# A change to a kernel

A Trainium2 kernel in Tile. Each change is traced through the code before it is run; then its result is given, and at the end why.

## The inputs

From the reference program:

~~~python
kernel_name = 'mk_recurrent_d2_jaxref_r8_4ca49e'
~~~

The reference program's inputs, by name, type and shape:

~~~text
L0_attn_x: float32 [2, 1024, 256]
L0_attn_W_Q: float32 [256, 256]
L0_attn_W_K: float32 [128, 256]
L0_attn_W_V: float32 [128, 256]
L0_attn_W_O: float32 [256, 256]
L0_ffn_lut: float32 [16]
L0_ffn_gate_idx: int32 [688, 256]
L0_ffn_up_idx: int32 [688, 256]
L0_ffn_down_idx: int32 [256, 688]
L1_attn_Wx: float32 [256, 256]
L1_attn_Ww: float32 [256, 256]
L1_attn_bw: float32 [256]
L1_attn_Wk: float32 [256, 256]
L1_attn_Wv: float32 [256, 256]
L1_attn_Wr: float32 [256, 256]
L1_attn_Wout: float32 [256, 256]
L1_attn_gamma: float32 [256]
L1_attn_beta: float32 [256]
L1_ffn_gate_w: float32 [8, 256]
L1_ffn_expert_gate: float32 [8, 176, 256]
L1_ffn_expert_up: float32 [8, 176, 256]
L1_ffn_expert_down: float32 [8, 256, 176]
L1_ffn_shared_gate: float32 [352, 256]
L1_ffn_shared_up: float32 [352, 256]
L1_ffn_shared_down: float32 [256, 352]
~~~

## The kernel

This version passes the check below. Parts that the changes do not touch are left out, as marked.

~~~python
import math
from contextlib import ExitStack
import numpy as np
import concourse.bass as bass
import concourse.tile as tile
from concourse import mybir
from concourse.bass import ts
from concourse._compat import with_exitstack
F32 = mybir.dt.float32
I32 = mybir.dt.int32
AF = mybir.ActivationFunctionType
ALU = mybir.AluOpType
AX = mybir.AxisListType
P = 128
B = 2
S = 1024
NT = B * S
NTC = NT // P
CPB = S // P
E = 256
KC = E // P
NBLK = NT // 512
BC = 512 // P
EPS = 1e-5
HD = 16
KV = 8
SLOT = 32
NQT = 4
HS = 24
INTER = 688
LUT = 16
F0 = [(i * P, min(P, INTER - i * P)) for i in range((INTER + P - 1) // P)]
NF0 = len(F0)
WLUT = 2 * KC * INTER + NF0 * E
NLEV = 7
HALF = P // 2
NH = 64
NE = 8
EI = 176
EH = EI // 2
SH_CH = 2 * EI
FS = [(i * P, min(P, SH_CH - i * P)) for i in range((SH_CH + P - 1) // P)]
NFS = len(FS)
NTILE = (2 * NT + NE * (P - 1)) // P
C_ID = 0
C_BEF = P
C_COL = 2 * P
C_TOK = 3 * P
C_TIL = C_TOK + NTC
# ... lines 50 to 53 left out
):
    with ExitStack() as st:
        att = st.enter_context(tc.tile_pool(name="att", bufs=1))
        att2 = st.enter_context(tc.tile_pool(name="att2", bufs=2))
        psum = bass.MemoryType.PSUM
        one = st.enter_context(tc.tile_pool(name="one", bufs=3, space=psum))
        ctxp = st.enter_context(tc.tile_pool(name="ctxp", bufs=1, space=psum))
        def bank(name):
            return one.tile([P, 512], F32, tag="one", name=name)
# ... lines 63 to 86 left out
        def stats(b, lo):
            mv = att.tile([P, BC, 2], F32, name=f"mv_a{b}_{lo}")
            for k in range(BC):
                bst = att2.tile([P, 6], F32, tag="bst", name=f"bst_a{b}_{lo + k}", bufs=4)
                nc.vector.bn_stats(bst, xs[:, b * CPB + lo + k, :])
                nc.vector.bn_aggr(mv[:, k, :], bst)
            rstd = att.tile([P, BC], F32, name=f"rstd_a{b}_{lo}")
            nc.scalar.activation(rstd, mv[:, :, 1], AF.Sqrt, bias=epst)
            nc.vector.reciprocal(rstd, rstd)
            for k in range(BC):
                mvs[b, lo + k] = mv[:, k, 0:1]
                rstds[b, lo + k] = rstd[:, k : k + 1]
# ... lines 99 to 101 left out
            xn = small.tile([P, E], F32, tag="xn", name=f"xn0_{t}", bufs=4)
# ... lines 103 to 161 left out
        LSTEP = WLUT // 8
        codes = {}
        def decode(piece, j):
            at = slice(piece * LSTEP, (piece + 1) * LSTEP)
            if j == 0:
                codes[piece] = att2.tile([P, LSTEP], I32, tag="idx", name=f"idx_{piece}")
                nc.sync.dma_start(codes[piece], idx_d[:, at])
            dst = wlut[:, at]
            if j:
                dst = att2.tile([P, LSTEP], F32, tag="pick", name=f"pick_{piece}_{j}", bufs=1)
            nc.gpsimd.tensor_scalar(
                dst, codes[piece], float(j), lut[:, j : j + 1], ALU.is_equal, ALU.mult
            )
            if j:
# ... lines 176 to 182 stand in the diff
            for c in range(BC):
                nc.tensor.transpose(ps[:, ts(c, P)], qns[b][:, T, BC * h + c], ident)
            qT = att2.tile([P, 512], F32, tag=tag, name=f"{tag}_{g}_{h}")
            nc.scalar.copy(qT, ps)
            qTs[tag, g, h] = qT
        def largest(n, pair, apart=False):
            g, u = divmod(n, 16)
            b, T = divmod(g, NQT)
            c, half = divmod(u, 2)
            if (g, c) not in tops:
                tops[g, c] = att2.tile([P, 2, 4], F32, tag="top", name=f"top_{g}_{c}", bufs=4)
# ... lines 194 to 199 left out
            for k in range(2):
                i = 2 * pair + k
                at = slice(SLOT * i, SLOT * (i + 1))
# ... lines 203 to 237 left out
        def gather(n):
# ... lines 239 to 244 left out
            if k == 0:
                cxs[g, h] = ctxp.tile([P, 512], F32, tag="cx", name=f"cx_{g}_{h}")
# ... lines 247 to 259 left out
        def divide(g, h):
            b, T = divmod(g, NQT)
            if b not in ctxs:
                ctxs[b] = att.tile([P, CPB, E], F32, tag="ctx", name=f"ctx_{b}")
            ps = bank(f"ctp_{g}_{h}")
            ct = cts.pop((g, h))
            for c in range(BC):
                nc.tensor.transpose(ps[:, ts(c, P)], ct[:, ts(c, P)], ident)
            psv = ps.rearrange("p (c i d) -> p c i d", c=BC, i=4)
            rd = att2.tile([P, BC, 4, 1], F32, tag="rd", name=f"rd_{g}_{h}")
            nc.vector.reciprocal(rd, psv[:, :, :, HD : HD + 1])
            nc.vector.tensor_tensor(
                ctxs[b][:, ts(h, BC), ts(T, 4 * HD)].rearrange("p c (i d) -> p c i d", i=4),
                psv[:, :, :, 0:HD],
# ... lines 274 to 286 stand in the diff
                    po[:, 0:E], cT[:, kc, :], wo[:, kc, :], start=(kc == 0), stop=(kc == KC - 1)
                )
            nc.scalar.copy(s_sb[:, t, :], po[:, 0:E])
        stats(0, 0)
        for c in range(BC):
            norm(0, c)
        turn_x(0, 0)
        stats(0, BC)
# ... lines 295 to 310 left out
        fill, proj = [], []
# ... lines 312 to 323 left out
        def top(pair, apart=False):
# ... lines 325 to 331 left out
            "g01 w20 w21 m1 g31 w23 w22 m0 g11 w02 w33 m0 g20 w31 w00 m1 m1 w01 w30 w11 m1 w10"
            " w03 m0 w12 m0 w13 w32"
        ).split()
        PERIODS = UNITS // 4
        beside = None
# ... lines 337 to 343 stand in the diff
                elif op[0] == "m":
                    top(int(op[1]))
                elif op[0] == "g":
                    gather(4 * (r - int(op[2])) + int(op[1]))
                if op == "m1" and q == 15:
                    for _ in range(4):
                        if decodes:
# ... lines 351 to 359 stand in the diff
            if half < 2 * GROUPS:
# ... lines 361 to 374 stand in the diff
                if f:
                    f.pop(0)()
@with_exitstack
def two_layer_kernel(
    ctx: ExitStack,
    tc: tile.TileContext,
    x_d,
    wqkv_d,
    wo_d,
# ... lines 384 to 389 stand in the diff
    gate_d,
    wgu_d,
    wd_d,
    wgs_d,
    wds_d,
    cst_d,
    msk_d,
    out_d,
):
    nc = tc.nc
    ctx.enter_context(tc.manual_schedule())
    pers = ctx.enter_context(tc.tile_pool(name="pers", bufs=1))
    small = ctx.enter_context(tc.tile_pool(name="small", bufs=2))
# ... lines 403 to 405 left out
    def bank1(name):
        return acc.tile([P, 512], F32, tag="acc", name=name)
    xs = pers.tile([P, NTC, E], F32, name="xs")
# ... lines 409 to 413 left out
    ident = cst[:, C_ID : C_ID + P]
    before = cst[:, C_BEF : C_BEF + P]
    cols = cst[:, C_COL : C_COL + P]
    tokid = cst[:, C_TOK : C_TOK + NTC]
    firsts = cst[:, C_TIL : C_TIL + NTILE + 1]
# ... lines 419 to 421 left out
    xnT = pers.tile([P, KC, NT], F32, name="xnT")
    s_sb = pers.tile([P, NTC, E], F32, name="s_sb")
# ... lines 424 to 428 left out
        ps = bank2(name)
        for kc in range(KC):
# ... lines 431 to 433 left out
    def merge(*streams):
        order = sorted(
            ((k + 0.5) / len(st), i, k) for i, st in enumerate(streams) for k in range(len(st))
        )
        for _, i, k in order:
            streams[i][k]()
    big = ctx.enter_context(tc.tile_pool(name="big", bufs=2, space=bass.MemoryType.PSUM))
    ffw = ctx.enter_context(ExitStack())
    wpool = ffw.enter_context(tc.tile_pool(name="ffw", bufs=1, side="right"))
# ... lines 443 to 445 left out
    wd0 = wlut[:, 2 * KC * INTER :].rearrange("p (k f) -> p k f", k=NF0)
    hT0 = {}
    def gate_up0(n, f, which):
        if f == 0 and which == 0:
            hT0[n] = pool0[0].tile([P, NF0, 512], F32, tag="hT", name=f"h0_{n}")
        lo, sz = F0[f]
        if which == 0:
            hT0["ps"] = bank2(f"gu0_{n}_{f}")
        ps = hT0["ps"]
        w = (wg0, wu0)[which]
        for kc in range(KC):
            nc.tensor.matmul(
                ps[:sz, which, :],
                w[:, kc, lo : lo + sz],
                xnT[:, kc, ts(n, 512)],
                start=(kc == 0),
                stop=(kc == KC - 1),
            )
        if which == 1:
# ... lines 465 to 474 stand in the diff
            lambda n=n, f=f, w=w: gate_up0(n, f, w)
# ... lines 476 to 525 stand in the diff
            st = small.tile([P, 6], F32, tag="bst", name=f"bst_{name}_{k}", bufs=4)
            nc.vector.bn_stats(st, src)
            nc.vector.bn_aggr(mv[:, k, :], st)
        sd = small.tile([P, BC], F32, tag="sd", name=f"sd_{name}")
        nc.scalar.activation(sd, mv[:, :, 1], AF.Sqrt, bias=epst)
# ... lines 531 to 538 stand in the diff
            xn = small.tile([P, E], F32, tag="xn", name=f"xn1_{t}", bufs=4)
            normalize(xn, xs[:, t, :], mv[:, k, 0:1], rstd[:, k : k + 1])
            nc.sync.dma_start(xn_h[ts(t, P), :], xn)
            rows.append(xn)
        xrows[n] = rows
        mv2, _, rstd2 = stats(rows, f"c{n}")
        mean = moe.tile([P, BC], F32, name=f"mean2_{n}")
        nc.vector.tensor_tensor(mean, mv2[:, :, 0], sd, ALU.mult)
        nc.vector.tensor_tensor(mean, mean, mv[:, :, 0], ALU.add)
        scale = moe.tile([P, BC], F32, name=f"scale2_{n}")
        nc.vector.tensor_tensor(scale, rstd, rstd2, ALU.mult)
        means2[n], scales2[n] = mean, scale
    def turn1(n):
        ps = transpose_block(xrows.pop(n), f"x1Tp_{n}")
        nc.scalar.copy(xnT[:, :, ts(n, 512)], ps)
    def logits(n):
        ps = bank1(f"logits_{n}")
        psv = ps[:, 0 : BC * NE].rearrange("p (t e) -> p t e", e=NE)
        for k in range(BC):
            for kc in range(KC):
                nc.tensor.matmul(
                    psv[:, k, :],
                    xnT[:, kc, ts(n * BC + k, P)],
                    gate[:, kc, :],
                    start=(kc == 0),
                    stop=(kc == KC - 1),
                )
        nc.vector.tensor_copy(pl[:, ts(n, BC), :], psv)
# ... lines 567 to 601 stand in the diff
            for kc in range(KC):
                nc.tensor.matmul(
                    ps[:sz, which, :],
                    wgs[:, kc, which * SH_CH + lo : which * SH_CH + lo + sz],
                    xnT[:, kc, ts(n, 512)],
                    start=(kc == 0),
                    stop=(kc == KC - 1),
# ... lines 609 to 772 stand in the diff
        xg = mt.tile([P, E], F32, tag="xg", name=f"xg_{i}", bufs=3)
        nc.gpsimd.indirect_dma_start(
            out=xg[:],
            out_offset=None,
            in_=xn_h[:, :],
            in_offset=bass.IndirectOffsetOnAxis(ap=who[:, i : i + 1], axis=0),
        )
        tiles["x", i] = xg
    def turn_x(i):
        ps = bank1(f"xgT_{i}")
        xg = tiles.pop(("x", i))
        for kc in range(KC):
# ... lines 785 to 788 left out
    def gate_up(i):
        e = nc.tensor.value_load(what[0:1, i : i + 1], min_val=0, max_val=NE - 1)
        tiles["e", i] = e
        ps = bank1(f"gue_{i}")
        xT = tiles.pop(("xT", i))
        for kc in range(KC):
# ... lines 795 to 801 left out
        sg = mt.tile([P, EI], F32, tag="sge", name=f"sge_{i}")
        nc.scalar.activation(sg, ps[:, 0:EI], AF.Silu)
        nc.vector.tensor_tensor(sg, sg, ps[:, EI : 2 * EI], ALU.mult)
        tiles["h", i] = sg
    def turn_h(i):
        ps = bank1(f"hgT_{i}")
        h = tiles.pop(("h", i))
# ... lines 809 to 815 stand in the diff
        e, hT = tiles.pop(("e", i)), tiles.pop(("hT", i))
        for k in range(2):
            nc.tensor.matmul(
                ps[:, 0:E],
                hT[:, k, :],
                wd[:, k, bass.ds(e * E, E)],
# ... lines 822 to 827 left out
    def experts():
        steps = []
# ... lines 830 to 836 left out
        return steps
    def collect(t):
        for k in range(2):
            yk = mt.tile([P, E], F32, tag=f"yk{k}", name=f"yk_{t}_{k}", bufs=YB)
            nc.gpsimd.indirect_dma_start(
                out=yk[:],
                out_offset=None,
                in_=y_h[:, :],
# ... lines 845 to 891 stand in the diff
        rows = []
        for k in range(BC):
            t = n * BC + k
            x2 = small.tile([P, E], F32, tag="xn", name=f"x2_{t}", bufs=4)
            normalize(x2, xs[:, t, :], means2[n][:, k : k + 1], scales2[n][:, k : k + 1])
            rows.append(x2)
        B_[n, "rows"] = rows
    def turn2(n):
# ... lines 900 to 916 stand in the diff
                nc.tensor.matmul(
                    pp[:, m, :],
                    wt[:, kc, ts(m, P)],
                    B_[n, "x"][:, kc, :],
                    start=(kc == 0),
                    stop=(kc == KC - 1),
                )
        bufs = 2 if what_ == "k" else 1
        dst = rec.tile([P, KC, 512], F32, tag=f"{what_}T", name=f"{what_}T_{n}", bufs=bufs)
        if what_ == "a":
            for m in range(KC):
                nc.scalar.activation(
                    dst[:, m, :], pp[:, m, :], AF.Sigmoid, bias=nbw[:, m : m + 1], scale=-1.0
                )
        elif what_ == "r":
            nc.scalar.activation(dst, pp, AF.Sigmoid)
        else:
            nc.scalar.copy(dst, pp)
        B_[n, what_] = dst
    def values(n, k):
        if k == 0:
            B_[n, "v"] = rec2.tile([P, BC, E], F32, tag="v", name=f"v_{n}")
        pp = bank1(f"vp_{n}_{k}")
        ppv = pp.rearrange("p (k d) -> p k d", k=2)
        for k2 in range(2):
            for kc in range(KC):
# ... lines 943 to 949 stand in the diff
        nc.scalar.copy(B_[n, "v"][:, k : k + 2, :], ppv)
    def inputs(n):
        return (
            [lambda: rows2(n), lambda: turn2(n)]
            + [lambda q=q: project(n, q) for q in "ark"]
            + [lambda k=k: values(n, k) for k in range(0, BC, 2)]
        )
    def diagonal(n, m):
        if m == 0:
            for par in range(2):
                at = half(par)
                nc.vector.tensor_tensor(rd[at, par], B_[n, "r"][at], B_[n, "a"][at], ALU.mult)
        ps = bank2(f"dia_{n}_{m}")
        psv = ps.rearrange("p a (c s) -> p a c s", c=BC)
        for c in range(BC):
            for par in range(2):
                at = half(par)
# ... lines 967 to 979 left out
    def level(n, lev):
# ... lines 981 to 989 left out
        ps = bank2(f"lev_{n}_{lev}")
        psv = ps.rearrange("p h (c a s) -> p (h c) a s", c=BC, a=2)
# ... lines 992 to 1005 left out
        for par in range(2):
            nc.vector.tensor_tensor(
                rv[:, par, :, 1, :],
                rv[:, par, :, 1, :],
                dec[:, :, 0:1].to_broadcast([P, q, m]),
                ALU.mult,
            )
        nc.vector.tensor_tensor(
# ... lines 1014 to 1019 stand in the diff
            .rearrange("p (n s) -> p n s", s=m)
            .unsqueeze(1)
            .to_broadcast([P, 16, nb, m]),
            ps.rearrange("p h (q n s) -> p (h q) n s", n=nb, s=m),
# ... lines 1024 to 1062 left out
    def reads(n):
        v = B_[n, "v"]
        py = bank2(f"y_{n}")
        pyv = py.rearrange("p m (c s) -> p m c s", c=BC)
        for c in range(BC):
# ... lines 1068 to 1077 left out
            for m in range(KC):
                for par in range(2):
                    at = half(par)
# ... lines 1081 to 1087 left out
        yT = rec.tile([P, KC, 512], F32, tag="yT", name=f"yT_{n}")
        nc.scalar.copy(yT, py)
        B_[n, "y"] = yT
    def result(n, k):
        po = bank1(f"s1_{n}_{k}")
        pov = po.rearrange("p (k d) -> p k d", k=2)
        for k2 in range(2):
            for m in range(KC):
# ... lines 1096 to 1102 stand in the diff
        nc.scalar.copy(s_sb[:, n * BC + k : n * BC + k + 2, :], pov)
    def recur(n):
        return (
            [lambda m=m: diagonal(n, m) for m in range(KC)]
            + [lambda lev=lev: level(n, lev) for lev in range(NLEV)]
# ... lines 1108 to 1144 stand in the diff
def _qkv_rows():
    q = np.empty((2, 2 * KV, 8), np.int64)
    k = np.empty((2, KV, 8), np.int64)
    for half in range(2):
        for dd in range(8):
            d = 8 * half + dd
            for hs in range(2 * KV):
                T, i = divmod(hs, 4)
# ... lines 1153 to 1158 left out
def _constants():
    f = np.float32
    pos = np.arange(S, dtype=f)
# ... lines 1162 to 1171 left out
    msk = np.zeros((P, NLEV, HALF), np.int32)
# ... lines 1173 to 1177 left out
def _arrays(i):
# ... lines 1179 to 1185 left out
    wo = _chunks(i["L0_attn_W_O"][:, rows].T, KC)
    down0 = np.zeros((NF0 * P, E), i["L0_ffn_down_idx"].dtype)
    down0[:INTER] = i["L0_ffn_down_idx"].T
    idx = np.concatenate(
        [
            _chunks(i["L0_ffn_gate_idx"].T, KC).reshape(P, -1),
            _chunks(i["L0_ffn_up_idx"].T, KC).reshape(P, -1),
            _chunks(down0, NF0).reshape(P, -1),
# ... lines 1194 to 1202 stand in the diff
    ds = np.zeros((NFS * P, E), np.float32)
    ds[:SH_CH] = i["L1_ffn_shared_down"].T
    down = i["L1_ffn_expert_down"].reshape(NE, E, 2, EH).transpose(3, 2, 0, 1)
    rope, cst, msk = _constants()
    arrays = {
        "x": i["L0_attn_x"].reshape(NT, E),
        "wqkv": _chunks(wqkv, KC),
        "wo": wo,
# ... lines 1211 to 1216 stand in the diff
        "gate": _chunks(i["L1_ffn_gate_w"].T, KC),
        "wgu": _chunks(gu.reshape(NE * 2 * EI, E).T, KC),
        "wd": down.reshape(EH, 2, NE * E),
        "wgs": _chunks(gs.T, KC),
        "wds": _chunks(ds, NFS),
        "cst": cst,
        "msk": msk,
    }
    return {f"in_{n}": np.ascontiguousarray(a) for n, a in arrays.items()}
def kernel(**inputs):
# ... lines 1227 to 1230 left out
    args = [
        nc.dram_tensor(n, a.shape, mybir.dt.from_np(a.dtype), kind="ExternalInput").ap()
# ... lines 1233 to 1239 left out
~~~

## The check

Each version is built for the chip and then run in the instruction-level simulator with its race detector on. The run must end, and the outputs must be finite and agree with the reference within bounds. A version can fail by a data race, a semaphore race, a deadlock, NaN or inf, wrong values, a read of memory that it has not written, or a refusal by the build. The simulator fills memory that was never written with NaN and refuses most reads of bytes that still belong to an earlier tile. Tile gives a tile its slot at its first write; tiles of one tag take their slots in the order in which the code first writes them, while other ready work may be reordered; a deadlock over slots is found when the kernel is built.

## Change 1, to the kernel above

~~~diff
--- before.py
+++ after.py
@@ -176,7 +176,12 @@
                 nc.gpsimd.tensor_tensor(wlut[:, at], wlut[:, at], dst, ALU.add)
         GROUPS = B * NQT
         UNITS = 16 * GROUPS
-        qTs, tops, es, cxs, cts, ctxs = {}, {}, {}, {}, {}, {}
+        qTs, tops, es, cxs, cts, ctxs, cTs = {}, {}, {}, {}, {}, {}, {}
+        def projections(b):
+            return [lambda: turn_c(b, 0)] + [
+                lambda c=c: (turn_c(b, c + 1) if c + 1 < CPB else None, project(b, c))
+                for c in range(CPB)
+            ]
         def turn_q(g, h, tag):
             b, T = divmod(g, NQT)
             ps = bank(f"{tag}p_{g}_{h}")
@@ -274,13 +279,17 @@
                 rd.to_broadcast([P, BC, 4, HD]),
                 ALU.mult,
             )
-        def project(b, c):
+        def turn_c(b, c):
             t = b * CPB + c
             ps = bank(f"cTp_{t}")
             for kc in range(KC):
                 nc.tensor.transpose(ps[:, ts(kc, P)], ctxs[b][:, c, ts(kc, P)], ident)
             cT = att2.tile([P, KC, P], F32, tag="cT", name=f"cT_{t}")
             nc.scalar.copy(cT, ps[:, 0:E].rearrange("p (k s) -> p k s", k=KC))
+            cTs[t] = cT
+        def project(b, c):
+            t = b * CPB + c
+            cT = cTs.pop(t)
             po = bank(f"so_{t}")
             for kc in range(KC):
                 nc.tensor.matmul(
@@ -337,7 +346,7 @@
         for r in range(PERIODS + 1):
             last = r == PERIODS
             if not ahead[1] and beside is None:
-                beside = tail()
+                beside = tail(bank)
             for q, op in enumerate(ORDER):
                 if op[0] == "w" and not last:
                     weigh(4 * r + int(op[1]), int(op[2]))
@@ -351,9 +360,8 @@
                             decode(*decodes.pop(0))
                     if fill:
                         fill.pop(0)()
-                    for f in proj[:2]:
-                        f()
-                    del proj[:2]
+                if proj and q in (3, 8, 14, 20):
+                    proj.pop(0)()
                 if beside and q in (2, 6, 11, 15, 20, 24):
                     beside.pop(0)()
             half = (r + 1) // 2 if r % 2 else (r + 4) // 2
@@ -361,14 +369,13 @@
                 turn_q(half // 2, half % 2, "qTb" if r % 2 else "qTa")
             if fill:
                 fill.pop(0)()
-            for f in proj[:2]:
-                f()
-            del proj[:2]
+            if proj:
+                proj.pop(0)()
             if r >= 2 and r % 2 == 0:
                 g, h = divmod(r // 2 - 1, 2)
                 divide(g, h)
                 if h == 1 and g % NQT == NQT - 1:
-                    proj += [lambda b=g // NQT, c=c: project(b, c) for c in range(CPB)]
+                    proj += projections(g // NQT)
         assert not (fill or decodes)
         while proj or beside:
             for f in (proj, beside):
@@ -384,6 +391,7 @@
     rope_d,
     lut_d,
     idx_d,
+    fold_d,
     w1_d,
     gb_d,
     bw_d,
@@ -465,10 +473,26 @@
             sg = pool0[0].tile([P, 512], F32, tag="sg", name=f"sg0_{n}_{f}")
             nc.scalar.activation(sg[:sz], ps[:sz, 0, :], AF.Silu)
             nc.vector.tensor_tensor(hT0[n][:sz, f, :], sg[:sz], ps[:sz, 1, :], ALU.mult)
+    def down0(n, k, bank):
+        t = n * BC + k
+        po = bank(f"d0_{t}")
+        for f, (lo, sz) in enumerate(F0):
+            nc.tensor.matmul(
+                po[:, 0:E],
+                hT0[n][:sz, f, ts(k, P)],
+                wd0[:sz, f, :],
+                start=(f == 0),
+                stop=(f == NF0 - 1),
+            )
+        g = pool0[0].tile([P, E], F32, tag="g", name=f"g0_{t}")
+        nc.scalar.activation(g, po[:, 0:E], AF.Silu)
+        sgt = pool0[0].tile([P, E], F32, tag="sgt", name=f"sgt0_{t}")
+        nc.gpsimd.tensor_tensor(sgt, s_sb[:, t, :], g, ALU.mult)
+        nc.gpsimd.tensor_tensor(xs[:, t, :], xs[:, t, :], sgt, ALU.add)
     EARLY = 2
     pool0 = []
     seq0 = ExitStack()
-    def tail():
+    def tail(bank):
         seq0.close()
         pool0.append(ffw.enter_context(tc.tile_pool(name="ff0", bufs=2, side="right")))
         return [
@@ -476,50 +500,34 @@
             for n in range(EARLY)
             for f in range(NF0)
             for w in range(2)
-        ]
+        ] + [lambda n=n, k=k: down0(n, k, bank) for n in range(EARLY) for k in range(BC)]
     b0 = seq0.enter_context(tc.tile_pool(name="b0", bufs=1, side="right"))
     attention(
         nc, tc, big, b0, small, xs, xnT, s_sb, wlut, ident, epst, wqkv_d, rope_d, lut_d, idx_d, wo_d, tail
     )
     acc = ctx.enter_context(tc.tile_pool(name="acc", bufs=4, space=bass.MemoryType.PSUM))
     moe = ctx.enter_context(tc.tile_pool(name="moe", bufs=1))
+    w1 = moe.tile([P, KC, 4, E], F32, name="w1")
+    nc.sync.dma_start(w1, w1_d)
+    gb = moe.tile([P, 2, KC], F32, name="gb")
+    nc.sync.dma_start(gb, gb_d)
+    bw = moe.tile([P, KC], F32, name="bw")
+    nc.sync.dma_start(bw, bw_d)
     gate = moe.tile([P, KC, NE], F32, name="gate")
     nc.sync.dma_start(gate, gate_d)
-    wgs = moe.tile([P, KC, 2 * SH_CH], F32, name="wgs")
-    nc.sync.dma_start(wgs, wgs_d)
+    msk = moe.tile([P, NLEV, HALF], I32, name="msk")
+    nc.sync.dma_start(msk, msk_d)
     wds = moe.tile([P, NFS, E], F32, name="wds")
     nc.sync.dma_start(wds, wds_d)
-    wgu = moe.tile([P, KC, NE * 2 * EI], F32, name="wgu")
-    nc.sync.dma_start(wgu, wgu_d)
-    wd = moe.tile([EH, 2, NE * E], F32, name="wd")
-    nc.sync.dma_start(wd, wd_d)
-    gb = moe.tile([P, 2, KC], F32, name="gb")
-    nc.sync.dma_start(gb, gb_d)
-    w1 = moe.tile([P, KC, 6, E], F32, name="w1")
-    nc.sync.dma_start(w1, w1_d)
-    bw = moe.tile([P, KC], F32, name="bw")
-    nc.sync.dma_start(bw, bw_d)
-    msk = moe.tile([P, NLEV, HALF], I32, name="msk")
-    nc.sync.dma_start(msk, msk_d)
     pl = moe.tile([P, NTC, NE], F32, name="lg")
-    ff0 = pool0[0]
+    rec = ctx.enter_context(tc.tile_pool(name="rec", bufs=1))
+    rec2 = ctx.enter_context(tc.tile_pool(name="rec2", bufs=2))
+    keep = ctx.enter_context(tc.tile_pool(name="keep", bufs=1))
+    rtp = ctx.enter_context(ExitStack())
+    shp = rtp.enter_context(tc.tile_pool(name="shp", bufs=1))
+    wgs = shp.tile([P, KC, 2 * SH_CH], F32, name="wgs")
+    nc.sync.dma_start(wgs, wgs_d)
     xrows, means2, scales2 = {}, {}, {}
-    def down0(n, k):
-        t = n * BC + k
-        po = bank1(f"d0_{t}")
-        for f, (lo, sz) in enumerate(F0):
-            nc.tensor.matmul(
-                po[:, 0:E],
-                hT0[n][:sz, f, ts(k, P)],
-                wd0[:sz, f, :],
-                start=(f == 0),
-                stop=(f == NF0 - 1),
-            )
-        g = ff0.tile([P, E], F32, tag="g", name=f"g0_{t}")
-        nc.scalar.activation(g, po[:, 0:E], AF.Silu)
-        sgt = ff0.tile([P, E], F32, tag="sgt", name=f"sgt0_{t}")
-        nc.gpsimd.tensor_tensor(sgt, s_sb[:, t, :], g, ALU.mult)
-        nc.gpsimd.tensor_tensor(xs[:, t, :], xs[:, t, :], sgt, ALU.add)
     def stats(rows, name):
         mv = small.tile([P, BC, 2], F32, tag="mv", name=f"mv_{name}")
         for k, src in enumerate(rows):
@@ -531,8 +539,11 @@
         rstd = small.tile([P, BC], F32, tag="rstd", name=f"rstd_{name}")
         nc.vector.reciprocal(rstd, sd)
         return mv, sd, rstd
+    first = {}
+    def measure1(n):
+        first[n] = stats([xs[:, n * BC + k, :] for k in range(BC)], f"b{n}")
     def norm1(n):
-        mv, sd, rstd = stats([xs[:, n * BC + k, :] for k in range(BC)], f"b{n}")
+        mv, sd, rstd = first.pop(n)
         rows = []
         for k in range(BC):
             t = n * BC + k
@@ -567,35 +578,13 @@
     def pair0(n, f):
         gate_up0(n, f, 0)
         gate_up0(n, f, 1)
-    for n in range(NBLK):
-        for k in range(BC):
-            down0(n, k)
-        if n + 1 < NBLK:
-            more = [lambda f=f: pair0(n + 2, f) for f in range(NF0)] if n + 2 < NBLK else []
-            norm1(n)
-            for f, step in enumerate(more):
-                step()
-                if f == 2:
-                    turn1(n)
-                if f == 3:
-                    logits(n)
-            if not more:
-                turn1(n)
-                logits(n)
-    norm1(NBLK - 1)
-    ffw.close()
-    rec = ctx.enter_context(tc.tile_pool(name="rec", bufs=1))
-    rec2 = ctx.enter_context(tc.tile_pool(name="rec2", bufs=2))
-    keep = ctx.enter_context(tc.tile_pool(name="keep", bufs=1))
-    shp = ctx.enter_context(tc.tile_pool(name="shp", bufs=1))
-    hS = {}
-    def total(t):
-        n, k = divmod(t, BC)
-        lo = n * 512 + k % 2 * E
-        return xnT[:, k // 2, lo : lo + E]
+    hS = keep.tile([P, 2, 512], F32, name="hS")
+    hS2 = keep.tile([FS[2][1], NBLK, 512], F32, name="hS2")
+    def middle(n, f):
+        if f == 2:
+            return hS2[:, n, :]
+        return xnT[:, f, ts(n - 1, 512)] if n else hS[:, f, :]
     def gate_up_s(n, f):
-        if f == 0:
-            hS[n] = shp.tile([P, NFS, 512], F32, tag="hS", name=f"hS_{n}")
         lo, sz = FS[f]
         ps = bank2(f"gus_{n}_{f}")
         for which in range(2):
@@ -609,164 +598,162 @@
                 )
         sg = shp.tile([P, 512], F32, tag="sgs", name=f"sgs_{n}_{f}")
         nc.scalar.activation(sg[:sz], ps[:sz, 0, :], AF.Silu)
-        nc.vector.tensor_tensor(hS[n][:sz, f, :], sg[:sz], ps[:sz, 1, :], ALU.mult)
-    def down_s(n, k):
-        po = bank1(f"ds_{n}_{k}")
-        for k2 in range(2):
-            for f, (lo, sz) in enumerate(FS):
-                nc.tensor.matmul(
-                    po[:, ts(k2, E)],
-                    hS[n][:sz, f, ts(k + k2, P)],
-                    wds[:sz, f, :],
-                    start=(f == 0),
-                    stop=(f == NFS - 1),
-                )
-        nc.scalar.copy(xnT[:, k // 2, ts(n, 512)], po)
-    def shared(n):
-        return [lambda f=f: gate_up_s(n, f) for f in range(NFS)] + [
-            lambda k=k: down_s(n, k) for k in range(0, BC, 2)
-        ]
-    rtp = ctx.enter_context(ExitStack())
-    rt_pool = rtp.enter_context(tc.tile_pool(name="route", bufs=1))
-    rt_two = rtp.enter_context(tc.tile_pool(name="route2", bufs=2))
+        nc.vector.tensor_tensor(middle(n, f)[:sz], sg[:sz], ps[:sz, 1, :], ALU.mult)
     RS = [P, NTC, NE]
-    def wide(ap):
-        return ap.unsqueeze(2).to_broadcast(RS)
-    def rt(name, shape=RS):
-        return rt_pool.tile(shape, F32, name=name)
     wts = keep.tile([P, 2, NTC], F32, name="wts")
     places = keep.tile([P, NTC, 2], I32, name="places")
     who = keep.tile([P, NTILE], I32, name="who")
     what = keep.tile([P, NTILE], I32, name="what")
     prow = prio.unsqueeze(1).to_broadcast(RS)
-    mx, sm, pr = rt("mx", [P, NTC]), rt("sm", [P, NTC]), rt("pr")
-    eq, left = rt("eq"), rt("left")
-    tops = [rt(f"top{k}", [P, NTC]) for k in range(2)]
-    hots = [rt(f"hot{k}") for k in range(2)]
-    both, all1 = rt("both"), rt("all1", [P, P])
-    pad0, pad1 = rt("pad0", [P, 8 + NTC, NE]), rt("pad1", [P, 8 + NTC, NE])
-    begun = rt("begun", [P, NE, NTC])
-    ends = [rt(f"ends{k}", [P, 4 + NE]) for k in range(2)]
-    nt, base = rt("nt", [P, NE]), rt("base")
-    pos, slot = rt("pos", [P, NTC, 2]), rt("slot", [P, NTC, 2])
-    past, owner = rt("past", [P, 2 * NTC, NTILE + 1]), rt("owner", [P, NTILE, NE])
-    inside, from_ = rt("inside", [P, 2 * NTC, NTILE]), rt("from", [P, NTILE])
-    def route_probs():
-        nc.gpsimd.memset(all1, 1.0)
-        nc.gpsimd.memset(pad0, 0.0)
-        nc.gpsimd.memset(pad1, 0.0)
-        for k in range(2):
-            nc.gpsimd.memset(ends[k], 0.0)
-        nc.vector.tensor_reduce(mx, pl, AX.X, ALU.max)
-        nc.vector.tensor_tensor(pl, pl, wide(mx), ALU.subtract)
-        nc.scalar.activation(pl, pl, AF.Exp)
-        nc.vector.tensor_reduce(sm, pl, AX.X, ALU.add)
-        nc.vector.reciprocal(sm, sm)
-        nc.vector.tensor_tensor(pr, pl, wide(sm), ALU.mult)
-    def route_top(k):
-        src = left if k else pr
-        first = rt(f"first{k}", [P, NTC])
-        nc.vector.tensor_reduce(tops[k], src, AX.X, ALU.max)
-        nc.vector.tensor_tensor(eq, src, wide(tops[k]), ALU.is_equal)
-        nc.vector.tensor_tensor(eq, eq, prow, ALU.mult)
-        nc.vector.tensor_reduce(first, eq, AX.X, ALU.max)
-        nc.vector.tensor_tensor(hots[k], eq, wide(first), ALU.is_equal)
-        if k == 0:
-            nc.vector.scalar_tensor_tensor(left, hots[k], -2.0, pr, ALU.mult, ALU.add)
-        else:
-            nc.vector.tensor_tensor(both, hots[0], hots[1], ALU.add)
-    def route_weights():
-        den = rt("den", [P, NTC])
-        nc.vector.tensor_tensor(den, tops[0], tops[1], ALU.add)
-        nc.vector.tensor_scalar(den, den, 1e-20, None, ALU.add)
-        nc.vector.reciprocal(den, den)
-        for k in range(2):
-            nc.vector.tensor_tensor(wts[:, k, :], tops[k], den, ALU.mult)
-    def route_rank():
-        flat = both.rearrange("p c e -> p (c e)")
-        ps = bank1("rank")
-        nc.tensor.matmul(ps[:, 0:P], before, flat, start=True, stop=True)
-        nc.tensor.matmul(ps[:, P : 2 * P], all1, flat, start=True, stop=True)
-        psv = ps[:, 0 : 2 * P].rearrange("p (a c e) -> p a c e", a=2, e=NE)
-        nc.vector.tensor_copy(pad0[:, 8:, :], psv[:, 1])
-        src, dst = pad0, pad1
+    def wide(ap):
+        return ap.unsqueeze(2).to_broadcast(RS)
+    def route():
+        rt_pool = rtp.enter_context(tc.tile_pool(name="route", bufs=1))
+        rt_two = rtp.enter_context(tc.tile_pool(name="route2", bufs=2))
+        ops = []
+        def rt(name, shape=RS):
+            return rt_pool.tile(shape, F32, name=name)
+        def do(f, *args):
+            ops.append(lambda: f(*args))
+        v = nc.vector
+        mx, sm, pr = rt("mx", [P, NTC]), rt("sm", [P, NTC]), rt("pr")
+        eq, left = rt("eq"), rt("left")
+        tops = [rt(f"top{k}", [P, NTC]) for k in range(2)]
+        firsts_ = [rt(f"first{k}", [P, NTC]) for k in range(2)]
+        hots = [rt(f"hot{k}") for k in range(2)]
+        both, all1 = rt("both"), rt("all1", [P, P])
+        pads = [rt(f"pad{k}", [P, 8 + NTC, NE]) for k in range(2)]
+        begun = eq.rearrange("p c e -> p (c e)").rearrange("p (e c) -> p e c", e=NE)
+        ends = [rt(f"ends{k}", [P, 4 + NE]) for k in range(2)]
+        nt, base, den = rt("nt", [P, NE]), left, rt("den", [P, NTC])
+        pos, slot = rt("pos", [P, NTC, 2]), rt("slot", [P, NTC, 2])
+        past = rt("past", [P, 2 * NTC, NTILE + 1])
+        owner = past.rearrange("p c t -> p (c t)")[:, 0 : NTILE * NE].rearrange(
+            "p (t e) -> p t e", e=NE
+        )
+        inside, from_ = rt("inside", [P, 2 * NTC, NTILE]), rt("from", [P, NTILE])
+        for a, value in [(all1, 1.0)] + [(a, 0.0) for a in pads + ends]:
+            nc.gpsimd.memset(a, value)
+        do(v.tensor_reduce, mx, pl, AX.X, ALU.max)
+        do(v.tensor_tensor, pl, pl, wide(mx), ALU.subtract)
+        do(nc.scalar.activation, pl, pl, AF.Exp)
+        do(v.tensor_reduce, sm, pl, AX.X, ALU.add)
+        do(v.reciprocal, sm, sm)
+        do(v.tensor_tensor, pr, pl, wide(sm), ALU.mult)
+        for k, src in enumerate((pr, left)):
+            do(v.tensor_reduce, tops[k], src, AX.X, ALU.max)
+            do(v.tensor_tensor, eq, src, wide(tops[k]), ALU.is_equal)
+            do(v.tensor_tensor, eq, eq, prow, ALU.mult)
+            do(v.tensor_reduce, firsts_[k], eq, AX.X, ALU.max)
+            do(v.tensor_tensor, hots[k], eq, wide(firsts_[k]), ALU.is_equal)
+            if k == 0:
+                do(v.scalar_tensor_tensor, left, hots[k], -2.0, pr, ALU.mult, ALU.add)
+        do(v.tensor_tensor, both, hots[0], hots[1], ALU.add)
+        psv = {}
+        def rank():
+            flat = both.rearrange("p c e -> p (c e)")
+            ps = bank1("rank")
+            nc.tensor.matmul(ps[:, 0:P], before, flat, start=True, stop=True)
+            nc.tensor.matmul(ps[:, P : 2 * P], all1, flat, start=True, stop=True)
+            psv[0] = ps[:, 0 : 2 * P].rearrange("p (a c e) -> p a c e", a=2, e=NE)
+        do(rank)
+        do(lambda: v.tensor_copy(pads[0][:, 8:, :], psv[0][:, 1]))
+        src, dst = pads
         for step in (1, 2, 4, 8):
-            nc.vector.tensor_tensor(
-                dst[:, 8:, :], src[:, 8:, :], src[:, 8 - step : 8 + NTC - step, :], ALU.add
+            do(
+                v.tensor_tensor,
+                dst[:, 8:, :],
+                src[:, 8:, :],
+                src[:, 8 - step : 8 + NTC - step, :],
+                ALU.add,
             )
             src, dst = dst, src
-        nc.vector.tensor_tensor(
+        do(
+            v.tensor_tensor,
             begun,
             src[:, 8 + NTC - 1, :].unsqueeze(2).to_broadcast([P, NE, NTC]),
             firsts[:, 0:NTC].unsqueeze(1).to_broadcast([P, NE, NTC]),
             ALU.is_gt,
         )
-        nc.vector.tensor_reduce(nt, begun, AX.X, ALU.add)
-        nc.vector.tensor_scalar(ends[0][:, 4:], nt, float(P), None, ALU.mult)
+        do(v.tensor_reduce, nt, begun, AX.X, ALU.add)
+        do(v.tensor_scalar, ends[0][:, 4:], nt, float(P), None, ALU.mult)
         e0, e1 = ends
         for step in (1, 2, 4):
-            nc.vector.tensor_tensor(
-                e1[:, 4:], e0[:, 4:], e0[:, 4 - step : 4 + NE - step], ALU.add
-            )
+            do(v.tensor_tensor, e1[:, 4:], e0[:, 4:], e0[:, 4 - step : 4 + NE - step], ALU.add)
             e0, e1 = e1, e0
-        nc.vector.tensor_tensor(base, src[:, 7 : 7 + NTC, :], psv[:, 0], ALU.add)
-        nc.vector.tensor_tensor(
-            base, base, e0[:, 3 : 3 + NE].unsqueeze(1).to_broadcast(RS), ALU.add
+        do(lambda: v.tensor_tensor(base, src[:, 7 : 7 + NTC, :], psv[0][:, 0], ALU.add))
+        do(
+            v.tensor_tensor,
+            base,
+            base,
+            e0[:, 3 : 3 + NE].unsqueeze(1).to_broadcast(RS),
+            ALU.add,
         )
         for k in range(2):
-            nc.vector.tensor_tensor(eq, hots[k], base, ALU.mult)
-            nc.vector.tensor_reduce(pos[:, :, k], eq, AX.X, ALU.add)
-        nc.vector.tensor_copy(places, pos)
-        nc.vector.tensor_tensor(
+            do(v.tensor_tensor, eq, hots[k], base, ALU.mult)
+            do(v.tensor_reduce, pos[:, :, k], eq, AX.X, ALU.add)
+        flat = pos.rearrange("p c k -> p (c k)")
+        shape = [P, 2 * NTC, NTILE + 1]
+        do(
+            v.tensor_tensor,
+            past,
+            flat.unsqueeze(2).to_broadcast(shape),
+            firsts.unsqueeze(1).to_broadcast(shape),
+            ALU.is_ge,
+        )
+        do(v.tensor_reduce, slot.rearrange("p c k -> p (c k)"), past, AX.X, ALU.add)
+        do(v.tensor_scalar, slot, slot, -1.0, -float(P), ALU.add, ALU.mult)
+        do(v.tensor_tensor, slot, slot, pos, ALU.add)
+        do(v.tensor_tensor, inside, past[:, :, 0:NTILE], past[:, :, 1 : NTILE + 1], ALU.subtract)
+        do(
+            v.tensor_tensor,
+            inside.rearrange("p (c k) t -> p c (k t)", k=2),
+            inside.rearrange("p (c k) t -> p c (k t)", k=2),
+            tokid.unsqueeze(2).to_broadcast([P, NTC, 2 * NTILE]),
+            ALU.mult,
+        )
+        at, whop = {}, []
+        def match(c):
+            at[c] = rt_two.tile([P, 2, P], F32, tag="at", name=f"at_{c}")
+            v.tensor_tensor(
+                at[c],
+                slot[:, c, :].unsqueeze(2).to_broadcast([P, 2, P]),
+                cols.unsqueeze(1).to_broadcast([P, 2, P]),
+                ALU.is_equal,
+            )
+        def ids(c):
+            if c == 0:
+                whop.append(bank1("who"))
+            for k in range(2):
+                nc.tensor.matmul(
+                    whop[0][:, 0:NTILE],
+                    at[c][:, k, :],
+                    inside[:, 2 * c + k, :],
+                    start=(c == 0 and k == 0),
+                    stop=(c == NTC - 1 and k == 1),
+                )
+        for c in range(NTC + 1):
+            if c < NTC:
+                do(match, c)
+            if c:
+                do(ids, c - 1)
+        do(lambda: v.tensor_copy(who, whop[0][:, 0:NTILE]))
+        do(
+            v.tensor_tensor,
             owner,
             firsts[:, 0:NTILE].unsqueeze(2).to_broadcast([P, NTILE, NE]),
             e0[:, 4:].unsqueeze(1).to_broadcast([P, NTILE, NE]),
             ALU.is_ge,
         )
-        nc.vector.tensor_reduce(from_, owner, AX.X, ALU.add)
-        nc.vector.tensor_scalar(what, from_, float(NE - 1), None, ALU.min)
-    def route_tiles():
-        flat = pos.rearrange("p c k -> p (c k)")
-        shape = [P, 2 * NTC, NTILE + 1]
-        nc.vector.tensor_tensor(
-            past,
-            flat.unsqueeze(2).to_broadcast(shape),
-            firsts.unsqueeze(1).to_broadcast(shape),
-            ALU.is_ge,
-        )
-        nc.vector.tensor_reduce(slot.rearrange("p c k -> p (c k)"), past, AX.X, ALU.add)
-        nc.vector.tensor_scalar(slot, slot, -1.0, -float(P), ALU.add, ALU.mult)
-        nc.vector.tensor_tensor(slot, slot, pos, ALU.add)
-        nc.vector.tensor_tensor(
-            inside, past[:, :, 0:NTILE], past[:, :, 1 : NTILE + 1], ALU.subtract
-        )
-        nc.vector.tensor_tensor(
-            inside.rearrange("p (c k) t -> p c (k t)", k=2),
-            inside.rearrange("p (c k) t -> p c (k t)", k=2),
-            tokid.unsqueeze(2).to_broadcast([P, NTC, 2 * NTILE]),
-            ALU.mult,
-        )
-    whop = []
-    def route_ids(c):
-        if c == 0:
-            whop.append(bank1("who"))
-        at = rt_two.tile([P, 2, P], F32, tag="at", name=f"at_{c}", bufs=3)
-        nc.vector.tensor_tensor(
-            at,
-            slot[:, c, :].unsqueeze(2).to_broadcast([P, 2, P]),
-            cols.unsqueeze(1).to_broadcast([P, 2, P]),
-            ALU.is_equal,
-        )
+        do(v.tensor_reduce, from_, owner, AX.X, ALU.add)
+        do(v.tensor_scalar, what, from_, float(NE - 1), None, ALU.min)
+        do(v.tensor_copy, places, pos)
+        do(v.tensor_tensor, den, tops[0], tops[1], ALU.add)
+        do(v.tensor_scalar, den, den, 1e-20, None, ALU.add)
+        do(v.reciprocal, den, den)
         for k in range(2):
-            nc.tensor.matmul(
-                whop[0][:, 0:NTILE],
-                at[:, k, :],
-                inside[:, 2 * c + k, :],
-                start=(c == 0 and k == 0),
-                stop=(c == NTC - 1 and k == 1),
-            )
-        if c == NTC - 1:
-            nc.vector.tensor_copy(who, whop[0][:, 0:NTILE])
+            do(v.tensor_tensor, wts[:, k, :], tops[k], den, ALU.mult)
+        return ops
     tiles = {}
     YB = 4
     def fetch(i):
@@ -809,7 +796,7 @@
         for k in range(2):
             nc.tensor.transpose(ps[:EH, ts(k, P)], h[:, ts(k, EH)], ident)
         hT = mt.tile([EH, 2, P], F32, tag="hTe", name=f"hTe_{i}")
-        nc.vector.tensor_copy(hT, ps[:EH, 0 : 2 * P].rearrange("p (k s) -> p k s", k=2))
+        nc.scalar.copy(hT, ps[:EH, 0 : 2 * P].rearrange("p (k s) -> p k s", k=2))
         tiles["hT", i] = hT
     def down(i):
         ps = bank1(f"dne_{i}")
@@ -845,47 +832,65 @@
                 in_offset=bass.IndirectOffsetOnAxis(ap=places[:, t, k : k + 1], axis=0),
             )
             tiles["y", t, k] = yk
+    def weights(t):
+        dg = mt.tile([P, 2, P], F32, tag="dg", name=f"dg_{t}")
+        for k in range(2):
+            nc.scalar.activation(dg[:, k, :], ident, AF.Copy, scale=wts[:, k, t : t + 1])
+        tiles["dg", t] = dg
     def combine(t):
-        g = total(t)
+        n, c = divmod(t, BC)
+        po = bank1(f"sum_{t}")
+        for f, (lo, sz) in enumerate(FS):
+            nc.tensor.matmul(
+                po[:, 0:E],
+                middle(n, f)[:sz, ts(c, P)],
+                wds[:sz, f, :],
+                start=(f == 0),
+                stop=False,
+            )
+        dg = tiles.pop(("dg", t))
         for k in range(2):
-            nc.vector.scalar_tensor_tensor(
-                g, tiles.pop(("y", t, k)), wts[:, k, t : t + 1], g, ALU.mult, ALU.add
-            )
-        nc.scalar.activation(g, g, AF.Silu)
+            nc.tensor.matmul(
+                po[:, 0:E], dg[:, k, :], tiles.pop(("y", t, k)), start=False, stop=(k == 1)
+            )
+        g = mt.tile([P, E], F32, tag="g", name=f"g1_{t}")
+        nc.scalar.activation(g, po[:, 0:E], AF.Silu)
         o = mt.tile([P, E], F32, tag="o", name=f"o_{t}")
         nc.vector.tensor_tensor(o, s_sb[:, t, :], g, ALU.mult)
         nc.vector.tensor_tensor(o, o, xs[:, t, :], ALU.add)
         nc.sync.dma_start(out_d[ts(t, P), :], o)
-    def combines(lo, hi):
-        steps = [lambda: collect(0), lambda: collect(1)] if lo == 0 else []
-        for t in range(lo, hi):
+    def combines():
+        steps = [lambda t=t: (collect(t), weights(t)) for t in range(2)]
+        for t in range(NTC):
             if t + 2 < NTC:
-                steps.append(lambda t=t: collect(t + 2))
+                steps.append(lambda t=t: (collect(t + 2), weights(t + 2)))
             steps.append(lambda t=t: combine(t))
         return steps
     nbw = rec.tile([P, KC], F32, name="nbw")
     wxw = rec.tile([P, KC, E], F32, name="wxw")
     zero = rec.tile([P, KC, NH], F32, name="zero")
     rd = rec.tile([P, 2, KC, 512], F32, name="rd")
+    fold = rd.rearrange("p a r s -> p (a r s)").rearrange("p (k f d) -> p k f d", k=KC, d=E)
+    nc.sync.dma_start(fold[:, :, 0:2, :], fold_d)
     w = rec.tile([P, BC, KC, 2, P], F32, name="w")
     B_ = {}
     last = {}
     def rec_setup():
         nc.vector.tensor_scalar(nbw, bw, -1.0, None, ALU.mult)
         nc.vector.memset(zero, 0.0)
-        nc.gpsimd.memset(rd, 0.0)
         ps = bank1("wxwp")
         psv = ps.rearrange("p (k d) -> p k d", k=KC)
         for kc in range(KC):
             for k in range(KC):
                 nc.tensor.matmul(
                     psv[:, kc, :],
-                    w1[:, k, 0, ts(kc, P)],
-                    w1[:, k, 4, :],
+                    fold[:, k, 0, ts(kc, P)],
+                    fold[:, k, 1, :],
                     start=(k == 0),
                     stop=(k == KC - 1),
                 )
         nc.scalar.copy(wxw, psv)
+        nc.gpsimd.memset(rd, 0.0)
     def half(par):
         return slice(64 * par, 64 * (par + 1))
     def rows2(n):
@@ -900,17 +905,16 @@
         ps = transpose_block(B_.pop((n, "rows")), f"x2Tp_{n}")
         x2T = rec.tile([P, KC, 512], F32, tag="x2T", name=f"x2T_{n}")
         for kc in range(KC):
-            nc.vector.tensor_scalar(
+            nc.scalar.activation(
                 x2T[:, kc, :],
                 ps[:, kc, :],
-                gb[:, 0, kc : kc + 1],
-                gb[:, 1, kc : kc + 1],
-                ALU.mult,
-                ALU.add,
+                AF.Identity,
+                bias=gb[:, 1, kc : kc + 1],
+                scale=gb[:, 0, kc : kc + 1],
             )
         B_[n, "x"] = x2T
     def project(n, what_):
-        wt = {"a": wxw, "r": w1[:, :, 1, :], "k": w1[:, :, 2, :]}[what_]
+        wt = {"a": wxw, "r": w1[:, :, 0, :], "k": w1[:, :, 1, :]}[what_]
         pp = bank2(f"{what_}p_{n}")
         for m in range(KC):
             for kc in range(KC):
@@ -943,7 +947,7 @@
                 nc.tensor.matmul(
                     ppv[:, k2, :],
                     B_[n, "x"][:, kc, ts(k + k2, P)],
-                    w1[:, kc, 3, :],
+                    w1[:, kc, 2, :],
                     start=(kc == 0),
                     stop=(kc == KC - 1),
                 )
@@ -1014,6 +1018,16 @@
             kv[:, :, 0, :], kv[:, :, 0, :], dec[:, :, 1:2].to_broadcast([P, q, m]), ALU.mult
         )
         nb = HALF // m
+        if nb <= 2:
+            for j in range(nb):
+                at = slice(2 * m * j, 2 * m * j + m)
+                nc.scalar.copy(
+                    w[at].rearrange("p c r a s -> p (c r a) s")[
+                        :, :, 2 * m * j + m : 2 * m * (j + 1)
+                    ],
+                    ps[at].rearrange("p h (q n s) -> p (h q) n s", n=nb, s=m)[:, :, j, :],
+                )
+            return
         nc.vector.copy_predicated(
             w.rearrange("p c r a (n h s) -> p (c r a) n h s", h=2, s=m)[:, :, :, 1, :],
             msk[:, lev, :]
@@ -1096,7 +1110,7 @@
                 nc.tensor.matmul(
                     pov[:, k2, :],
                     B_[n, "y"][:, m, ts(k + k2, P)],
-                    w1[:, m, 5, :],
+                    w1[:, m, 3, :],
                     start=(m == 0),
                     stop=(m == KC - 1),
                 )
@@ -1108,37 +1122,55 @@
             + [lambda: turn_k(n), lambda: states(n), lambda: reads(n)]
             + [lambda k=k: result(n, k) for k in range(0, BC, 2)]
         )
-    steps = shared(0) + shared(1)
-    steps.pop(0)()
-    steps.pop(0)()
+    def pair0(n, f):
+        gate_up0(n, f, 0)
+        gate_up0(n, f, 1)
+    def second(n):
+        return [lambda k=k: down0(n, k, bank1) for k in range(BC)]
+    def firsts1(n):
+        return [
+            lambda: measure1(n),
+            lambda: norm1(n),
+            lambda: turn1(n),
+            lambda: logits(n),
+        ]
+    main = [lambda f=f: pair0(2, f) for f in range(NF0)] + second(2)
+    main += [lambda f=f: pair0(3, f) for f in range(NF0)] + second(3)
+    early = firsts1(0)
+    early[2:2] = [rec_setup]
+    early += firsts1(1)[:2] + inputs(0)[:2] + firsts1(1)[2:] + inputs(0)[2:]
+    blk, third = recur(0), firsts1(2)
+    early += blk[:4]
+    for k in range(4):
+        early += [third[k], blk[4 + k]]
+    early += blk[8:9]
+    rest = blk[9:]
+    merge(main, early)
+    measure1(NBLK - 1)
+    rest.pop(0)()
+    norm1(NBLK - 1)
+    ffw.close()
+    late = ctx.enter_context(tc.tile_pool(name="late", bufs=1, side="right"))
+    wgu = late.tile([P, KC, NE * 2 * EI], F32, name="wgu")
+    nc.sync.dma_start(wgu, wgu_d)
+    wd = late.tile([EH, 2, NE * E], F32, name="wd")
+    nc.sync.dma_start(wd, wd_d)
+    gus = [lambda n=n, f=f: gate_up_s(n, f) for n in range(NBLK) for f in range(NFS)]
+    rest.pop(0)()
+    gus.pop(0)()
     turn1(NBLK - 1)
-    steps.pop(0)()
+    rest.pop(0)()
+    gus.pop(0)()
     logits(NBLK - 1)
-    rec_setup()
-    ids = [lambda c=c: route_ids(c) for c in range(NTC)]
-    merge(
-        [
-            route_probs,
-            lambda: route_top(0),
-            lambda: route_top(1),
-            route_weights,
-            route_rank,
-            route_tiles,
-        ],
-        steps,
-    )
-    merge(ids, inputs(0))
+    merge(route(), gus[:3] + rest + gus[3:] + inputs(1))
     rtp.close()
     mt = ctx.enter_context(tc.tile_pool(name="mt", bufs=2))
     ex = experts()
-    third = (len(ex) + 2) // 3
-    for n in range(NBLK):
-        beside = ex[n * third : (n + 1) * third]
-        if n + 1 < NBLK:
-            merge(recur(n), beside, inputs(n + 1))
-        else:
-            merge(recur(n), shared(2) + shared(3), combines(0, 2 * BC))
-    for step in combines(2 * BC, NTC):
+    cuts = [0, len(ex) * 3 // 10, len(ex) * 6 // 10, len(ex)]
+    for n in range(1, NBLK):
+        beside = ex[cuts[n - 1] : cuts[n]]
+        merge(recur(n), beside, inputs(n + 1) if n + 1 < NBLK else [])
+    for step in combines():
         step()
 def _chunks(w, n):
     return np.ascontiguousarray(w.reshape((n, P) + w.shape[1:]).swapaxes(0, 1))
@@ -1194,9 +1226,8 @@
         ],
         axis=1,
     )
-    w1 = np.stack(
-        [i["L1_attn_Wx"].T] + [i[f"L1_attn_{n}"] for n in ("Wr", "Wk", "Wv", "Ww", "Wout")], axis=1
-    )
+    fold = np.stack([i["L1_attn_Wx"].T, i["L1_attn_Ww"]], axis=1)
+    w1 = np.stack([i[f"L1_attn_{n}"] for n in ("Wr", "Wk", "Wv", "Wout")], axis=1)
     gb = np.stack([i["L1_attn_gamma"].reshape(KC, P).T, i["L1_attn_beta"].reshape(KC, P).T], 1)
     gu = np.stack([i["L1_ffn_expert_gate"], i["L1_ffn_expert_up"]], axis=1)
     gs = np.concatenate([i["L1_ffn_shared_gate"], i["L1_ffn_shared_up"]], axis=0)
@@ -1211,6 +1242,7 @@
         "rope": rope,
         "lut": np.broadcast_to(i["L0_ffn_lut"][None, :], (P, LUT)),
         "idx": idx,
+        "fold": _chunks(fold, KC),
         "w1": _chunks(w1, KC),
         "gb": gb,
         "bw": i["L1_attn_bw"].reshape(KC, P).T,
~~~

### Trace

1. The hunks in order, without judgement.
- Attention: `project` is split into `turn_c` (tag "cT", 2 slots) and `project`. `projections` staggers them, and `proj` drains at q 3, 8, 14, 20.
- `tail(bank)` now appends eight `down0` steps using bank tag "one" (3 slots) and tags "g", "sgt" of pool ff0.
- Loads: `w1` shrinks to 4 matrices, `fold_d` goes into a view of `rd`, and `wgu`/`wd` move to a right-side pool "late".
- `stats`/`norm1` are split by `measure1` through the dict `first`.
- Shared FFN: its middles are kept in `hS`, `hS2` and dead `xnT` blocks. `down_s` is gone, and `combine` does its matmuls.
- Routing becomes a list of small closures. `begun`, `base` and `owner` alias `eq`, `left` and `past`.
- `hTe` evacuation and the `turn2` affine move to ScalarE.
- `level` gets plain copies when `nb <= 2`.
- The main sequence is merged anew: `main` with `early`, then `rest`, `gus`, `route`, `inputs(1)`, and the experts.
- Host arrays `fold` and `w1` are rebuilt.

2. Projections: `projections(b)` gives turn 0, then (turn 1, project 0), up to (None, project 7). `turn_c(b, c+1)` makes a second "cT" tile while cT_c is still live. The tag has two slots, so cT_2 takes the slot of cT_0 after project 0. The `cTs` dict writes each key one step before its pop. This closes.

3. Does `down0` in the tail read `s_sb` before `project` writes it? Twenty-four `gate_up0` steps precede it, at six per period inside the loop over `r`. Batch 0's projections are queued at r = 8 and drain five per period. The start of `beside` depends on `ahead`, whose lines are left out. This place stays open, without a finding.

4. Fold: `rd` is [P, 2, 2, 512], 2048 floats. The view has k = 2, f = 4, d = 256. The DMA fills f 0 and 1 from [128, 2, 2, 256], which matches `_chunks(fold, KC)`. `rec_setup` reads f 0 and 1 and then issues `nc.gpsimd.memset(rd, 0.0)`, a write after those reads within one tile. `diagonal` writes `rd` later. The indices of `w1` become r 0, k 1, v 2, out 3, and the host order is Wr, Wk, Wv, Wout. They agree.

5. Merge of `main` and `early`. `main` has 6+4+6+4 = 20 steps. `early` has 5 + 2 + 2 + 2 + 5 = 16, then 4, 8 and 1, giving 29. `measure1(2)` is index 20, key 20.5/29 = 0.707; the last `down0(2, 3)` is index 9, key 0.475. So `xs` is finished first. `turn1(2)` overwrites `xnT` block 2 at 24.5/29 = 0.84, after `pair0(2, 5)` at 0.275. `measure1(3)` follows the merge. Data order holds.

6. Slots of "mv", "sd", "rstd", two each: `measure1(n)` takes one and `norm1(n)` takes another through `stats(rows, ...)`. No other printed `stats` call falls between a `measure1` and its `norm1`, so the printed uses fit.

7. Slots of "xn", four. Both users are printed:
`xn = small.tile([P, E], F32, tag="xn", name=f"xn1_{t}", bufs=4)` in `norm1`, and
`x2 = small.tile([P, E], F32, tag="xn", name=f"x2_{t}", bufs=4)` in `rows2`.
Each makes four tiles held until a transposition, `turn1(n)` through `xrows.pop(n)` or `turn2(n)` through `B_.pop((n, "rows"))`. The new order is
`early += firsts1(1)[:2] + inputs(0)[:2] + firsts1(1)[2:] + inputs(0)[2:]`.
Expanded: `measure1(1)`, `norm1(1)`, `rows2(0)`, `turn2(0)`, `turn1(1)`, `logits(1)`. Does anything free a slot between `norm1(1)` and `rows2(0)`?
- `norm1(0)` fills the slots with xn1_0..3, and `turn1(0)` releases them.
- `norm1(1)` fills all four with xn1_4..7, and they also feed `xrows[1]`.
- `rows2(0)` first writes x2_0. It needs a slot of xn1_4..7. Their last readers are the transposes in `turn1(1)`, which comes two steps later.
- `merge` sorts by key but keeps each stream's own order, and `main` contributes only `pair0` and `down0`, so nothing moves `turn1(1)` up.

8. Could TensorE do `turn1(1)` first? The kernel enters `tc.manual_schedule()`. If that keeps code order, TensorE reaches the x2_0 transposes of `turn2(0)` before those of `turn1(1)`. TensorE's matmuls run in program order, as the Trainium skill's TensorE page says, so it stalls there. If ready work were reordered instead, the PSUM tag still fixes the order: the printed body of the block transposer begins `ps = bank2(name)`, for x2Tp_0 and x1Tp_1 alike. Tiles of one tag are first written in code order, so x1Tp_1's first write must follow x2Tp_0's first write, a transpose of an x2 tile. The cycle is: x2_0 write waits for the release of an xn1_4..7 tile; that release waits for `turn1(1)`; `turn1(1)` waits behind `turn2(0)`; `turn2(0)` waits for x2_0. All four slots are in it, so no choice of slot breaks it.

9. Other `xn` places: `norm1(2)`, a `level`, `turn1(2)` has no `rows2` between. `norm1(3)` precedes `turn1(3)`, and `rows2(1)` is in the later merge. Only block 1 is caught.

10. Shared middles: `gate_up_s(n, f)` for n ≥ 1 writes `xnT` block n-1, whose readers `gate_up_s(n-1, 0..2)` and `logits(n-1)` come earlier. For n = 1 they are the first three `gus`. `middle(n, 2)` is [96, 512] in `hS2`, with 352 - 256 = 96 rows. Good.

11. Routing aliases: `begun` is reduced into `nt` before `eq` is rewritten. `base` writes `left` after the second top. `owner` is written after `inside` was formed from `past`. The lambda for `base` sees the final `src`, which is not rebound later. No fault.

12. `level`: lev 5 has m = 32, nb = 2, with rows 0-31 and 64-95 and columns 32-63 and 96-127. Lev 6 has m = 64, nb = 1, rows 0-63, columns 64-127. Starts 0 and 64 are quadrant starts, and ScalarE may read PSUM. `combine` accumulates five fp32 matmuls into one bank, start on the first and stop on the last. `weights` reads `wts`, written at the end of `route`, before `combines`. SBUF totals cannot be formed from the printed lines.

13. Weighing: the "xn" cycle at `rows2(0)` is certain on either reading of scheduling, and a slot deadlock is found when the kernel is built. The open start of `beside` and the unsummed space are only possible faults. The forecast is a deadlock over the four "xn" slots.

Verdict before the run: it deadlocks (chance of passing: 6 in 100).

### Result

The version deadlocked.

~~~text
DeadlockException: Deadlock detected!
Tile x2_0_5589 (needed by I-5590, InstTensorScalarPtr from kernel.py::435) is waiting for a slot of tag 'xn' of pool 'small' (bufs=4); all of that tag's slots are held by xn1_4_5547, xn1_5_5550, xn1_6_5553, xn1_7_5556.
If the tiles on a line above must be live at the same time, raise bufs= for their tag or give some of them another tag.
  line 1268, in kernel: with tile.TileContext(nc) as tc:
~~~

## Trying a fix

Steps 7 and 8 found it: `x2_0` of `rows2(0)` waits on tag 'xn' (bufs=4), held by `xn1_4` to `xn1_7` until `turn1(1)`, ordered after `turn2(0)`. A repair moves `turn1(1)` forward. In `combines`, `weights(t + 2)` likewise requests a third 'dg' tile before `combine(t)`.

~~~diff
--- before.py
+++ after.py
@@ -864,6 +864,8 @@
         for t in range(NTC):
             if t + 2 < NTC:
-                steps.append(lambda t=t: (collect(t + 2), weights(t + 2)))
-            steps.append(lambda t=t: combine(t))
+                steps.append(lambda t=t: collect(t + 2))
+            steps.append(
+                lambda t=t: (combine(t), weights(t + 2) if t + 2 < NTC else None)
+            )
         return steps
     nbw = rec.tile([P, KC], F32, name="nbw")
@@ -1139,5 +1141,5 @@
     early = firsts1(0)
     early[2:2] = [rec_setup]
-    early += firsts1(1)[:2] + inputs(0)[:2] + firsts1(1)[2:] + inputs(0)[2:]
+    early += firsts1(1)[:3] + inputs(0)[:2] + firsts1(1)[3:] + inputs(0)[2:]
     blk, third = recur(0), firsts1(2)
     early += blk[:4]
~~~

`turn1(1)` now releases all four 'xn' tiles before `rows2(0)` writes one, and `turn2(0)` releases those before `norm1(2)`. With `weights(t + 2)` after `combine(t)`, at most two 'dg' tiles are live in code order. Neither edit adds space, and `xnT` block 1 has no reader left in `main`. The remaining risks are faults hidden so far: the start of `beside`, the unsummed space, and left-out lines. A pass is likelier than not. Chance of passing: 77 in 100.

The patched version passed the check.

The run confirms that moving `turn1(1)` cures the deadlock for the check; the patched version was not run on a chip. The order given up there is `rows2(0)` and `turn2(0)` ahead of `turn1(1)`. The 'dg' hunk was not tested alone, so its need is unproven. The word "likewise" in the try goes too far: in the printed lines the matmuls of `combine(t)` read `dg_{t}` and wait for nothing that `weights(t + 2)` writes. The third 'dg' tile would wait for them on another engine, and those lines show no cycle. Another place to mend is `norm1(1)`, which could come after `turn2(0)`.

## Why change 1 failed

The deciding rule is that tiles of one tag share its `bufs` slots, and a slot frees only after the last use of its tile, here the last reader. The sharing and the holding are in the message; the release is how Tile frees tiles, which the check's statement does not say. Before the change the tag was shared too, but `norm1` and `turn1` had finished for every block before any `rows2` ran.

On a chip. The build stops while the instructions are being ordered, so no program exists and nothing reaches a chip.

The trace in hindsight. The forecast was right. Step 7 decided it, and step 8 closed the cycle.

Step 3 is false in "Batch 0's projections are queued at r = 8". With `divmod(r // 2 - 1, 2)`, r = 8 gives g = 1, h = 1; g = 3, h = 1 needs r = 16.

Step 7 is false in "Both users are printed". A third user of the tag is printed, the `xn0_{t}` tile from `small` in the attention code. It comes before the merged sequence and is not among the holders in the message, so the finding stands.

Step 8 rests partly on left-out lines: the header above `ps = bank2(name)` is not printed, and the effect of `manual_schedule` is assumed. The message does not print the link through `turn2(0)`. It is read from code order, and the pass with `turn1(1)` moved ahead bears it out, since the other hunk does not touch tag 'xn'. Step 12 takes m from unprinted lines.

The patched version shares the doubts left in steps 3 and 12, on the start of `beside` and on SBUF space. Its pass settles both for the check.

To carry over. When steps of two streams are interleaved by hand, list every user of each shared tag and count the tiles still awaiting their last reader at each new first write. Where a group fills all `bufs` slots, the last readers that must free a slot for a tile of the next group of that tag must not wait for that tile, whether directly, through the order of an engine, or through the slots of another tag.
